# A change to a kernel

A Trainium2 kernel in raw Bass. Each change is traced through the code before it is run; then its result is given, and at the end why.

## The inputs

From the reference program:

~~~python
kernel_name = 'mk_adaln_d2_jaxref_r8_752cd1'
~~~

The reference program's inputs, by name, type and shape:

~~~text
L0_attn_x: float32 [4, 256, 256]
L0_attn_Wq: float32 [256, 2048]
L0_attn_Wk: float32 [256, 2048]
L0_attn_Wv: float32 [256, 2048]
L0_attn_Wz: float32 [256, 2048]
L0_attn_Wa: float32 [256, 16]
L0_attn_Wb: float32 [256, 16]
L0_attn_conv_q_w: float32 [2048, 4]
L0_attn_conv_k_w: float32 [2048, 4]
L0_attn_conv_v_w: float32 [2048, 4]
L0_attn_norm_w: float32 [2048]
L0_attn_Wout: float32 [2048, 256]
L0_ffn_lut: float32 [16]
L0_ffn_gate_idx: int32 [688, 256]
L0_ffn_up_idx: int32 [688, 256]
L0_ffn_down_idx: int32 [256, 688]
L0_c: float32 [4, 256]
L0_wmod: float32 [256, 1536]
L1_attn_wq_codes: float32 [256, 2048]
L1_attn_wq_scales: float32 [8, 2048]
L1_attn_bq: float32 [2048]
L1_attn_wk_codes: float32 [256, 2048]
L1_attn_wk_scales: float32 [8, 2048]
L1_attn_bk: float32 [2048]
L1_attn_wv_codes: float32 [256, 2048]
L1_attn_wv_scales: float32 [8, 2048]
L1_attn_bv: float32 [2048]
L1_attn_wo_codes: float32 [2048, 256]
L1_attn_wo_scales: float32 [64, 256]
L1_attn_bo: float32 [256]
L1_ffn_norm_w: float32 [256]
L1_ffn_gate_w: float32 [32, 256]
L1_ffn_w13: float32 [32, 256, 256]
L1_ffn_w2: float32 [32, 128, 256]
L1_ffn_shared_gate_w: float32 [256, 128]
L1_ffn_shared_up_w: float32 [256, 128]
L1_ffn_shared_down_w: float32 [128, 256]
L1_c: float32 [4, 256]
L1_wmod: float32 [256, 1536]
~~~

## The kernel

This version passes the check below. Parts that the changes do not touch are left out, as marked.

~~~python
from contextlib import ExitStack
import concourse.bass as bass
from concourse import mybir
ALU = mybir.AluOpType
ACT = mybir.ActivationFunctionType
AX = mybir.AxisListType
F32 = mybir.dt.float32
I32 = mybir.dt.int32
U32 = mybir.dt.uint32
P = 128
B, S, D = 4, 256, 256
T = B * S
KC = D // P
NT = T // P
H, HD, TAPS = 16, 128, 4
PAD = TAPS - 1
BAND = T + B * PAD
INTER, LUT = 688, 16
MT = -(-INTER // P)
# ... lines 20 to 25 stand in the diff
EW = 3 * D
# ... lines 27 to 33 stand in the diff
    ctx = ExitStack()
    named = {}
    def sg(name):
        if name not in named:
            named[name] = ctx.enter_context(nc.semaphore(name))
# ... lines 39 to 45 stand in the diff
        return ctx.enter_context(nc.sbuf_tensor(name, [P, cols], dt))[:, :]
    with ctx:
        psum = ctx.enter_context(nc.psum_tensor("psum", [P, 8 * 512], F32))[:, :]
        def bank(i, n=512):
            return psum[:, i * 512:i * 512 + n]
        x_t, h_t, G = sb("x_t", KC * T), sb("h_t", KC * T), sb("G", H * T)
        cst, par_in = sb("cst", C_ALL), sb("par_in", M_ALL)
        lut_w = sb("lut_w", LUTC)
        ident, ones, inv_d = cst[:, C_ID:C_ID + P], cst[:, C_ONE:C_ONE + P], cst[:, C_INV:C_INV + P]
# ... lines 55 to 66 stand in the diff
        stat, rstd, neg_half = few(NT), few(NT), few(2 * NT)
        ct = [few(KC * B), few(KC * B)]
# ... lines 69 to 78 stand in the diff
            for n in sizes:
                v.append(arena[:, o:o + n])
                o += n
# ... lines 82 to 97 stand in the diff
            T, T, T, T, T, T, 512, 512, 4 * 512, QKV, QKV, QKV, QKV, QKV, QKV, H * D, H * D)
        q_sb, k_sb, v_sb, prob, code, scl, w1 = [q0, q1], [k0, k1], [v0, v1], [p0, p1], [code0, code1], [scl0, scl1], [w10, w11]
        (xr, we0, we1, cb0, cb1, sg0, sg1, aa0, aa1, ov, code_t, oh, lg, ex, mk, eqs, pos, tot, m8, mi, mif) = carve(
# ... lines 101 to 107 stand in the diff
            return v.rearrange("p (b s) -> p b s", b=B)
        def by_tile(v, n=P):
            return v.rearrange("p (i t) -> p i t", t=n)
        def over_cols(v, n):
            return v.unsqueeze(2).broadcast_to([P, v.shape[1], n])
        def over_tiles(v, n):
            return v.unsqueeze(1).broadcast_to([P, n, v.shape[1]])
# ... lines 115 to 117 left out
        SA, CA, GA, SB_, CB, GB = range(6)
        block = ctx.enter_context(nc.Block())
        def mean_pe(pe, tag):
            for n in range(2):
                for k in range(KC):
# ... lines 123 to 135 stand in the diff
                i = nc.tensor.matmul(bank(4 + n), ones, ln_b[:, n * 512:n * 512 + 512], start=True, stop=True)
            i.then_inc(norm(tag, "spread")[0], 1)
        def square_act(act, tag, src, ready):
            act.wait_ge(*norm(*ready))
            nc.scalar.activation(ln_sq, src, ACT.Square).then_inc(norm(tag, "sq")[0], 1)
        def centre_dve(dve, tag):
            dve.wait_ge(*norm(tag, "mean"))
            for k in range(KC):
# ... lines 144 to 151 stand in the diff
                .then_inc(norm(tag, "diag")[0], 1)
        def rstd_pool(pool, tag):
            pool.wait_ge(*norm(tag, "stat"))
            nc.gpsimd.tensor_tensor(rstd, stat, neg_half[:, 0:NT], ALU.pow).then_inc(norm(tag, "rstd")[0], 1)
        def modulate_dve(dve, tag, l, w_shift, w_scale):
            dve.wait_ge(*norm(tag, "spread"))
            for k in range(KC):
                i = nc.vector.tensor_tensor(chunk(ln_c, k), chunk(ln_c, k), psum[:, 4 * 512:4 * 512 + T], ALU.mult)
            i.then_inc(norm(tag, "scaled")[0], 1)
            dve.wait_ge(*norm(tag, "scaled"))
            for k in range(KC):
                for b in range(B):
                    c = slice(k * T + b * S, k * T + b * S + S)
                    i = nc.vector.tensor_scalar(h_t[:, c], ln_c[:, c], modv(l, w_scale, k, b), modv(l, w_shift, k, b),
                                                ALU.mult, ALU.add)
            i.then_inc(norm(tag, "out")[0], 1)
        def layer_norm_dve(dve, tag, l, w_shift, w_scale):
            centre_dve(dve, tag)
            stat_dve(dve, tag, 1e-5)
            diag_dve(dve, tag)
            modulate_dve(dve, tag, l, w_shift, w_scale)
        def layer_norm_pe(pe, tag):
            mean_pe(pe, tag)
            var_pe(pe, tag)
            spread_pe(pe, tag)
# ... lines 177 to 185 left out
        def slot(i):
            return psum[:, i * T:i * T + T]
# ... lines 188 to 206 left out
        def since(h, n):
            return not isinstance(h, int) or h >= n
        def evens(h):
            return min(h + 1, H) if isinstance(h, int) else h + 1
        @block.sync
# ... lines 212 to 251 stand in the diff
                turn(2 * i, i, 0, True)
# ... lines 253 to 261 stand in the diff
                sp.dma_start(code[par], a["qkv_codes"][h]).then_inc(sg(f"a1_w{par}"), 16)
# ... lines 263 to 271 left out
            with sp.Fori(0, H // 2 - 1) as i:
                for par in range(2):
                    sp.wait_ge(sg("a1_wmul"), 2 * i + par + 1)
# ... lines 275 to 290 stand in the diff
            load_e(NE - 1, 0)
            for k in range(KC):
                sp.wait_ge(sg("y_out"), k + 1)
                sp.dma_start(out[:, k * T:(k + 1) * T], chunk(x_t, k)).then_inc(sg("out_written"), 16)
# ... lines 295 to 302 stand in the diff
                        i = nc.tensor.matmul(bank(6 + l)[:, f * B:f * B + B],
                                             wmod[l][:, k * 6 * D + f * P:k * 6 * D + f * P + P],
                                             ct[l][:, k * B:k * B + B], start=(k == 0), stop=(k == KC - 1))
# ... lines 306 to 312 stand in the diff
                for k in range(KC):
# ... lines 314 to 329 left out
            def turn(h, hh, par, st):
                def w(j, k):
                    return wh[par][:, (j * KC + k) * P:(j * KC + k) * P + P]
                if 1 in st:
                    pe.wait_ge(sg(f"a0_w{par}"), 16 * (hh + 1))
                    if since(h, 1):
                        pe.wait_ge(sg("a0_silu_v"), h)
# ... lines 337 to 342 stand in the diff
                    for i in range(NT):
                        t = nc.tensor.transpose(s_block(i), sz[par][:, i * P:i * P + P], ident)
                    t.then_inc(sg("a0_gT"), 1)
                if 1 in st:
# ... lines 347 to 359 stand in the diff
                    for i in range(NT):
# ... lines 361 to 378 left out
                if 1 in st:
# ... lines 380 to 389 stand in the diff
                    pe.wait_ge(sg("a0_v_tok"), h)
                    pe.wait_ge(sg("a0_silu_z"), evens(h))
# ... lines 392 to 399 left out
                    m.then_inc(sg("a0_o"), 1)
# ... lines 401 to 407 stand in the diff
                        for h in range(H):
# ... lines 409 to 412 left out
            spread_pe(pe, "r0")
# ... lines 414 to 420 stand in the diff
                for o in range(KC):
# ... lines 422 to 425 left out
            for m in range(MT):
# ... lines 427 to 429 left out
                project(slot(0), lambda k: lut_w[:, k * INTER + m * P:k * INTER + m * P + r], r).then_inc(sg("f_g"), 1)
# ... lines 431 to 523 left out
            nc.tensor.matmul(bank(2)[:, 0:NT * E], ones, mk, start=True, stop=True).then_inc(sg("moe_count"), 1)
            pe.wait_ge(sg("moe_oh"), 1)
            for t in range(NT):
                i = nc.tensor.matmul(bank(3)[0:1, 0:E], tok_id[:, t:t + 1], oh[:, t * E:t * E + E], start=(t == 0), stop=(t == NT - 1))
# ... lines 528 to 540 stand in the diff
                    for n in range(2):
                        for k in range(KC):
# ... lines 543 to 549 stand in the diff
                        i = nc.tensor.matmul(bank(4 + 2 * m + n), we[par][:, 2 * D + m * P:2 * D + m * P + P],
                                             aa[par][:, n * 512:n * 512 + 512], start=first, stop=last, skip_group_check=True)
# ... lines 552 to 566 stand in the diff
            for l in range(2):
                nc.scalar.activation(ct[l], ct[l], ACT.Silu).then_inc(sg("silu_c"), 1)
# ... lines 569 to 571 left out
            nc.scalar.activation(b_sb, psum[0:H, 2 * 512:2 * 512 + T], ACT.Copy).then_inc(sg("b_sb"), 1)
            def turn(h, hh, par, st):
                def cw(w, j):
                    return par_in[:, bass.ds(M_CW + (w * H + h) * TAPS + j, 1)]
                def silu_and_tap(w, s, dst):
# ... lines 577 to 584 left out
                            act.wait_ge(sg("a0_vT"), h - 1)
# ... lines 586 to 591 stand in the diff
                    if not since(h, 1):
# ... lines 593 to 595 left out
                if 3 in st:
                    act.wait_ge(sg("a0_gT"), h - 1)
                    nc.scalar.activation(G[:, bass.ds((h - 2) * T, T)], psum[:, 4 * 512:4 * 512 + T], ACT.Copy,
                                         scale=par_in[:, bass.ds(M_NW + h - 2, 1)]).then_inc(sg("a0_gT_sb"), 1)
                if 1 in st:
                    silu_and_tap(1, "k", ck)
                    silu_and_tap(2, "v", cv[par])
                    for s in "qk":
# ... lines 604 to 606 left out
                        nc.scalar.activation(sqr[s], c_[s], ACT.Square).then_inc(sg("a0_sq_" + s), 1)
# ... lines 608 to 610 left out
                    nc.scalar.activation(sz[par], slot(1), ACT.Silu).then_inc(sg("a0_silu_z"), 1)
                    act.wait_ge(sg("a0_ab"), h + 1)
                    nc.scalar.activation(gate, gate, ACT.Tanh, scale=0.5).then_inc(sg("a0_tanh"), 1)
                if 2 in st:
# ... lines 615 to 625 stand in the diff
            square_act(act, "n1", ln_c, ("n1", "centred"))
            for m in range(MT):
# ... lines 628 to 631 left out
                nc.scalar.activation(gsb[0:r, :], slot(0)[0:r, :], ACT.Silu).then_inc(sg("f_silu"), 1)
            square_act(act, "n2", ln_c, ("n2", "centred"))
            def turn1(h, hh, par, st):
                old = 1 - par
                def expo(b):
# ... lines 637 to 642 left out
                    for i in range(2):
                        e = nc.scalar.activation(prob[b % 2][:, i * S:i * S + S], bank(4 + b % 2)[:, i * S:i * S + S], ACT.Exp,
                                                 bias=nmax[:, 2 * b + i:2 * b + i + 1], scale=SCALE,
                                                 accum_out=rsum[:, 2 * b + i:2 * b + i + 1])
# ... lines 647 to 678 left out
            def expert(e, par):
# ... lines 680 to 682 left out
                nc.scalar.activation(sgl[par], slot(0), ACT.Silu).then_inc(sg("moe_silu"), 1)
# ... lines 684 to 687 left out
                expert(2 * i + 1, 1)
# ... lines 689 to 695 stand in the diff
                nc.vector.tensor_copy(mod[l], bank(6 + l)[:, 0:6 * n]).then_inc(done, 1)
# ... lines 697 to 713 left out
                i.then_inc(done, 1)
# ... lines 715 to 726 stand in the diff
                    for j in range(1, TAPS):
                        if j > 1:
                            dve.wait_ge(sg("a0_conv_" + s), 3 * h + j - 1)
                        nc.vector.scalar_tensor_tensor(by_batch(dst), by_batch(u[s])[:, :, j:j + S],
# ... lines 731 to 786 stand in the diff
                i = nc.vector.tensor_tensor(chunk(ln_c, k), slot(k), rb, ALU.mult)
# ... lines 788 to 927 left out
            dve.wait_ge(sg("moe_down"), NE)
            nc.vector.tensor_tensor(ln_c, psum[:, 4 * 512:8 * 512], h_t, ALU.add).then_inc(sg("y3"), 1)
            dve.wait_ge(sg("y3"), 1)
            residual_dve(dve, "y_out", 1, GB, ln_c)
# ... lines 932 to 940 stand in the diff
            i.then_inc(sg("pads"), 1)
            pool.wait_ge(sg("a_sb"), 1)
            pool.wait_ge(sg("in_cst"), 16)
            def turn(h, hh, par, st):
                def blocks(t):
                    return by_tile(t[:, 0:T])
                def seams(t):
# ... lines 948 to 963 stand in the diff
                    pool.wait_ge(sg("a0_b"), 16 * (h + 1))
                    nc.gpsimd.tensor_tensor(seams(gate), by_batch(gate[:, 0:T])[:, :, P:P + PAD],
                                            over_cols(a_head.rearrange("p (b j) -> p b j", j=2)[:, :, 0], PAD),
                                            ALU.mult).then_inc(sg("a0_ab_seam"), 1)
                    pool.wait_ge(sg("a0_ab_seam"), h + 1)
                    nc.gpsimd.tensor_tensor(blocks(gate), blocks(gate), over_cols(a_head, P), ALU.mult).then_inc(sg("a0_ab"), 1)
                    for j, s in enumerate("qk"):
                        pool.wait_ge(sg("a0_conv_" + s), 3 * h + 3)
                        if since(h, 1):
# ... lines 973 to 1010 stand in the diff
            rstd_pool(pool, "n2")
            def weights(h, par, hh):
                pool.wait_ge(sg(f"a1_w{par}"), 80 * (hh + 1))
                if since(h, 2):
                    pool.wait_ge(sg("a1_v"), h - 1)
                nc.gpsimd.tensor_tensor(w1[par], code[par], scl[par], ALU.mult).then_inc(sg("a1_wmul"), 1)
# ... lines 1017 to 1028 left out
def kernel(**inputs):
# ... lines 1030 to 1033 left out
    def rows(w):
        return np.ascontiguousarray(w.reshape(-1, P, w.shape[1]).transpose(1, 0, 2)).reshape(P, -1)
    def heads(ws):
        return np.ascontiguousarray(np.stack([w.reshape(KC, P, H, HD) for w in ws]).transpose(3, 2, 0, 1, 4)).reshape(H, P, -1)
# ... lines 1038 to 1040 left out
    d_, s_ = np.arange(P), np.arange(S)
# ... lines 1042 to 1045 left out
    cst = np.concatenate([
# ... lines 1047 to 1053 stand in the diff
    down = np.zeros((MT * P, D), np.int32)
# ... lines 1055 to 1062 left out
    arrays = {
# ... lines 1064 to 1067 left out
        "par_in": np.concatenate(
            [x[f"L0_attn_conv_{j}_w"].reshape(H, P, TAPS).transpose(1, 0, 2).reshape(P, -1) for j in "qkv"]
            + [per_head(x["L0_attn_norm_w"]), rows(x["L0_attn_Wa"]), rows(x["L0_attn_Wb"])]
# ... lines 1071 to 1077 stand in the diff
        "qkv_scales": np.ascontiguousarray(qkv_scales.transpose(3, 2, 0, 1, 4)).reshape(H, 4, QKV),
# ... lines 1079 to 1092 left out
~~~

## The check

Each version is built for the chip and then run in the instruction-level simulator with its race detector on. The run must end, and the outputs must be finite and agree with the reference within bounds. A version can fail by a data race, a semaphore race, a deadlock, NaN or inf, wrong values, a read of memory that it has not written, or a refusal by the build. The simulator fills memory that was never written with NaN and refuses most reads of bytes that still belong to an earlier tile. The race detector takes semaphore waits and drains, with what follows from them, as order. Queue order serves between TensorE's matmuls and transposes, except in the row-tile case below; on another engine it does not order a compute instruction's write after an earlier compute instruction's read, whatever the distance. It also counts as data races, when nothing orders them, two engines on one PSUM bank and 32-partition quadrant, reads included; two matmuls from different row tiles of one tiling mode into one bank and quadrant; and two Pool instructions in which different Q7 cores both read or both write the same 16 partitions, the cores being counted from each operand's start partition. A wait on an engine's compute instruction covers its earlier compute instructions. Most reads of SBUF or PSUM bytes last written under another tensor's name are refused, padding included.

## Change 1, to the kernel above

~~~diff
--- before.py
+++ after.py
@@ -20,6 +20,8 @@
 UPC = KC * INTER
 LUTC = 2 * UPC + MT * D
 LW = LUTC // H
+LTURN = LUT // 2
+LPRE = 4 * LW
 E, TOPK, CAP = 32, 4, 256
 NE = E + 1
 QKV = 3 * KC * P
@@ -27,7 +29,8 @@
 SCALE = float(HD) ** -0.5
 assert LW * H == LUTC and HD == P
 C_ID, C_ONE, C_INV, C_STRICT, C_MASK, C_SEAM, C_COS, C_SIN, C_IOTA, C_TOK = 0, 128, 256, 384, 512, 640, 643, 899, 1155, 1187
-C_ALL = 1195
+C_SEL = 1195
+C_ALL = C_SEL + 4 * NT - 1
 M_CW, M_NW, M_WA, M_WB, M_BQKV, M_BO, M_RMS, M_GW = 0, 192, 208, 240, 272, 320, 322, 324
 M_ALL = 324 + KC * E
 def build(nc, a, out, b_rows, code_rows):
@@ -39,7 +42,7 @@
         return named[name]
     def norm(tag, step):
         order = [t for t in ("n0", "r0", "n1", "n2", "n3", "n4")
-                 if t not in {"mean": "r0 n4", "centred": "r0 n4", "scaled": "r0 n4", "out": "r0 n4", "sq": "r0", "var": "r0"}
+                 if t not in {"mean": "r0 n4", "centred": "r0 n4", "scaled": "r0 n4", "out": "r0 n4", "sq": "r0", "var": "r0", "rows": "r0", "rows_sb": "r0"}
                  .get(step, "").split()]
         return sg("norm_" + step), order.index(tag) + 1
     def sb(name, cols, dt=F32):
@@ -55,12 +58,12 @@
         strict, mask, seam = cst[:, C_STRICT:C_STRICT + P], cst[:, C_MASK:C_MASK + P], cst[:, C_SEAM:C_SEAM + PAD]
         cos_t, sin_t = cst[:, C_COS:C_COS + S], cst[:, C_SIN:C_SIN + S]
         iota_e, tok_id = cst[:, C_IOTA:C_IOTA + E], cst[:, C_TOK:C_TOK + NT]
-        small = sb("small", 560)
+        small = sb("small", 680)
         used = [0]
         def few(n):
             v = small[:, used[0]:used[0] + n]
             used[0] += n
-            assert used[0] <= 560
+            assert used[0] <= 640
             return v
         mod = [few(6 * KC * B), few(6 * KC * B)]
         msgn, mabs = few(6 * KC * B), few(6 * KC * B)
@@ -69,10 +72,11 @@
         a_tok, a_head = few(H * NT), few(NT)
         ssq_s, rqk0, rqk1 = few(2 * NT), few(2 * NT), few(2 * NT)
         rqk = [rqk0, rqk1]
+        ss_all = few(H * NT)
         nmax, rsum, rinv = few(8), few(8), few(8)
         lut = few(LUT)
         a_star = few(2)
-        ARENA = 26256
+        ARENA = 24576
         arena = sb("arena", ARENA)
         def carve(*sizes, base=0):
             o, v = base, []
@@ -82,16 +86,19 @@
             assert o <= ARENA, o
             return v
         UW = B * (S + PAD)
-        (uq, uk, uv, cq, ck, cv0, cv1, swq, swk, qr, kr, sqq, sqk, sz0, sz1, gate, gm, A, v_tok, on, sqon, ssacc,
-         wh0, wh1, lidx, lt0, lt1, lacc) = carve(
-            UW, UW, UW, T, T, T, T, T, T, T, T, T, T, T, T, BAND, BAND, BAND, T, T, T, T,
-            4 * KC * P, 4 * KC * P, LW, LW, LW, LW)
+        (uq, uk, uv, cq, ck, cv0, cv1, swq, swk, qr, kr, sqq, sqk, sz0, sz1, gate, gm, A, v_tok, junk,
+         wh0, wh1, lidx, lt_all, lacc, rows_sb) = carve(
+            UW, UW, UW, T, T, T, T, T, T, T, T, T, T, T, T, BAND, BAND, BAND, T, P,
+            4 * KC * P, 4 * KC * P, LW, LTURN * LW, LW, P)
         u, c_ = {"q": uq, "k": uk, "v": uv}, {"q": cq, "k": ck}
         sw, rot, sqr = {"q": swq, "k": swk}, {"q": qr, "k": kr}, {"q": sqq, "k": sqk}
-        cv, sz, wh, lt = [cv0, cv1], [sz0, sz1], [wh0, wh1], [lt0, lt1]
+        cv, sz, wh = [cv0, cv1], [sz0, sz1], [wh0, wh1]
+        lt = [lt_all[:, j * LW:j * LW + LW] for j in range(LTURN)]
         lidx_i = lidx.bitcast(I32)
         wmod = [G[:, 0:KC * 6 * D], G[:, KC * 6 * D:2 * KC * 6 * D]]
         b_sb = G[0:H, 2 * KC * 6 * D:2 * KC * 6 * D + T]
+        (pre_idx, pre_tmp) = carve(LPRE, LUT * LPRE, base=5 * T)
+        (post_idx, post_tmp) = carve(LPRE, LPRE, base=9 * T + H * D)
         ln_c, ln_sq, ln_b, wout, rb, gsb, hsb0, hsb1 = carve(KC * T, KC * T, T, H * D, T, T, T, T)
         hsb = [hsb0, hsb1]
         (q0, q1, k0, k1, v0, v1, p0, p1, pt_all, code0, code1, scl0, scl1, w10, w11, wo_c, wo_s) = carve(
@@ -101,7 +108,7 @@
             KC * T, EW, EW, T, T, T, T, T, T, T, T, NT * E, NT * E, NT * E, NT * E, NT * E, NT * E, NT * E,
             NT * 8, NT * 8, NT * 8, base=5 * T)
         we, code_b, sgl, aa = [we0, we1], [cb0, cb1], [sg0, sg1], [aa0, aa1]
-        t_star = small[0:1, 520:520 + NE].bitcast(I32)
+        t_star = small[0:1, 640:640 + NE].bitcast(I32)
         def chunk(t, k):
             return t[:, k * T:(k + 1) * T]
         def by_batch(v):
@@ -123,13 +130,18 @@
                     i = nc.tensor.matmul(bank(n), inv_d, x_t[:, k * T + n * 512:k * T + n * 512 + 512],
                                          start=(k == 0), stop=(k == KC - 1))
             i.then_inc(norm(tag, "mean")[0], 1)
+        def select(i):
+            return cst[:, C_SEL + 2 * NT - 1 - i:C_SEL + 4 * NT - 1 - i]
         def var_pe(pe, tag):
             pe.wait_ge(*norm(tag, "sq"))
             for t in range(NT):
                 for k in range(KC):
-                    i = nc.tensor.matmul(bank(2)[:, t:t + 1], ln_sq[:, k * T + t * P:k * T + t * P + P], inv_d[:, 0:1],
-                                         start=(k == 0), stop=(k == KC - 1))
-            i.then_inc(norm(tag, "var")[0], 1)
+                    i = nc.tensor.matmul(bank(2)[0:2 * NT, 0:P], select(t), ln_sq[:, k * T + t * P:k * T + t * P + P],
+                                         start=(t == 0 and k == 0), stop=(t == NT - 1 and k == KC - 1))
+            i.then_inc(norm(tag, "rows")[0], 1)
+            pe.wait_ge(*norm(tag, "rows_sb"))
+            nc.tensor.transpose(bank(3)[:, 0:2 * NT], ln_b[0:2 * NT, 0:P], ident[0:2 * NT, 0:2 * NT])\
+                .then_inc(norm(tag, "var")[0], 1)
         def spread_pe(pe, tag):
             pe.wait_ge(*norm(tag, "diag"))
             for n in range(2):
@@ -144,8 +156,10 @@
                 i = nc.vector.tensor_tensor(chunk(ln_c, k), chunk(x_t, k), psum[:, 0:T], ALU.subtract)
             i.then_inc(norm(tag, "centred")[0], 1)
         def stat_dve(dve, tag, eps):
+            dve.wait_ge(*norm(tag, "rows"))
+            nc.vector.tensor_copy(ln_b[0:2 * NT, 0:P], bank(2)[0:2 * NT, 0:P]).then_inc(norm(tag, "rows_sb")[0], 1)
             dve.wait_ge(*norm(tag, "var"))
-            nc.vector.tensor_scalar(stat, bank(2)[:, 0:NT], eps, None, ALU.add).then_inc(norm(tag, "stat")[0], 1)
+            nc.vector.tensor_scalar(stat, bank(3)[:, 0:NT], 1.0 / D, eps, ALU.mult, ALU.add).then_inc(norm(tag, "stat")[0], 1)
         def diag_dve(dve, tag):
             dve.wait_ge(*norm(tag, "rstd"))
             nc.vector.tensor_tensor(by_tile(ln_b), over_tiles(ident, NT), over_cols(rstd, P), ALU.mult)\
@@ -212,40 +226,42 @@
         def _(sp):
             sp.dma_start(ct[0], a["c0"]).then_inc(sg("in_c"), 16)
             sp.dma_start(ct[1], a["c1"]).then_inc(sg("in_c"), 16)
+            sp.dma_start(x_t, a["x"]).then_inc(sg("in_x"), 16)
             sp.dma_start(cst, a["cst"]).then_inc(sg("in_cst"), 16)
-            sp.dma_start(x_t, a["x"]).then_inc(sg("in_x"), 16)
             sp.dma_start(wmod[0], a["wmod0"]).then_inc(sg("in_wmod0"), 16)
             sp.dma_start(wmod[1], a["wmod1"]).then_inc(sg("in_wmod1"), 16)
             sp.dma_start(par_in, a["par_in"]).then_inc(sg("in_par"), 16)
             sp.dma_start(lut, a["lut"].broadcast_to([P, LUT])).then_inc(sg("in_lut"), 16)
+            sp.dma_start(pre_idx.bitcast(I32), a["idx_pre"]).then_inc(sg("idx_pre"), 16)
+            sp.wait_ge(*norm("n0", "out"))
+            sp.wait_ge(sg("lut_pre"), LUT - 1)
             sp.dma_start(lidx_i, a["idx"][0]).then_inc(sg("a0_idx"), 16)
-            sp.wait_ge(*norm("n0", "out"))
             for par in range(2):
                 sp.dma_start(wh[par], a["w_qkvz"][par]).then_inc(sg(f"a0_w{par}"), 16)
             sp.wait_ge(sg("b_sb"), 1)
             sp.dma_start(b_rows, b_sb).then_inc(sg("b_rows"), 16)
             sp.wait_ge(sg("b_rows"), 16)
-            def lut_out(h):
-                sp.wait_ge(sg("a0_lut_add"), LUT * (h + 1))
-                sp.dma_start(lut_w[:, bass.ds(h * LW, LW)], lacc).then_inc(sg("a0_lut_out"), 16)
+            def lut_out(h, hh):
+                sp.wait_ge(sg("a0_lut_add"), LTURN * (h + 1))
+                sp.dma_start(lut_w[:, bass.ds(LPRE + hh * LW, LW)], lacc).then_inc(sg("a0_lut_out"), 16)
             def turn(h, hh, par, ahead):
                 if since(h, 1):
-                    for s in "qk":
-                        sp.wait_ge(sg("a0_rope_" + s), 2 * h)
-                    sp.wait_ge(sg("a0_gm"), 4 * (h - 1) + 2)
+                    sp.wait_ge(sg("a0_gm"), h)
                 sp.dma_start(gate[:, 0:T], b_rows[bass.ds(h, 1), :].broadcast_to([P, T])).then_inc(sg("a0_b"), 16)
-                if since(h, 1):
-                    lut_out(h - 1)
                 for s in "qk":
+                    if since(h, 1):
+                        sp.wait_ge(sg("a0_rope_" + s), h)
                     sp.wait_ge(sg("a0_conv_" + s), 3 * h + 3)
                     sp.dma_start(sw[s][0:64, :], c_[s][64:128, :]).then_inc(sg("a0_sw_" + s), 16)
                     sp.dma_start(sw[s][64:128, :], c_[s][0:64, :]).then_inc(sg("a0_sw_" + s), 16)
                 if ahead:
                     sp.wait_ge(sg("a0_z"), h + 1)
                     sp.dma_start(wh[par], a["w_qkvz"][h + 2]).then_inc(sg(f"a0_w{par}"), 16)
-                if ahead or par == 0:
-                    sp.wait_ge(sg("a0_lut_tmp"), LUT * (h + 1))
-                    sp.dma_start(lidx_i, a["idx"][h + 1]).then_inc(sg("a0_idx"), 16)
+                if par == 1:
+                    lut_out(h, hh)
+                    if ahead:
+                        sp.wait_ge(sg("a0_lut_tmp"), LTURN * (h + 1))
+                        sp.dma_start(lidx_i, a["idx"][hh + 1]).then_inc(sg("a0_idx"), 16)
             turn(0, 0, 0, True)
             turn(1, 0, 1, True)
             with sp.Fori(1, H // 2 - 1) as i:
@@ -253,9 +269,8 @@
                 turn(2 * i + 1, i, 1, True)
             turn(H - 2, H // 2 - 1, 0, False)
             turn(H - 1, H // 2 - 1, 1, False)
-            lut_out(H - 1)
             sp.wait_ge(sg("a0_gT_sb"), H)
-            sp.wait_ge(sg("a0_on"), H)
+            sp.dma_start(post_idx.bitcast(I32), a["idx_post"]).then_inc(sg("idx_post"), 16)
             sp.dma_start(wout, a["w_out"]).then_inc(sg("in_wout"), 16)
             sp.wait_ge(*norm("n2", "out"))
             def load1(h, par):
@@ -275,16 +290,23 @@
                     load1(2 * i + par + 2, par)
             sp.wait_ge(sg("moe_codeT"), 1)
             sp.dma_start(code_rows, code_t[0:NE, :]).then_inc(sg("code_rows"), 16)
+            def load_up(e, par):
+                sp.dma_start(we[par][:, 0:2 * D], a["w_moe"][e][:, 0:2 * D]).then_inc(sg(f"moe_w13_{par}"), 16)
+            def load_down(e, par):
+                sp.dma_start(we[par][:, 2 * D:EW], a["w_moe"][e][:, 2 * D:EW]).then_inc(sg(f"moe_w2_{par}"), 16)
             for e in range(2):
-                sp.dma_start(we[e], a["w_moe"][e]).then_inc(sg(f"moe_w{e}"), 16)
+                load_up(e, e)
+                load_down(e, e)
             sp.wait_ge(sg("code_rows"), 16)
             for e in range(2):
                 sp.dma_start(code_b[e], code_rows[e:e + 1, :].broadcast_to([P, T])).then_inc(sg(f"moe_c{e}"), 16)
             def load_e(e, par):
+                sp.wait_ge(sg("moe_u"), e - 1)
+                load_up(e, par)
                 sp.wait_ge(sg("moe_act"), 2 * (e - 1))
                 sp.dma_start(code_b[par], code_rows[bass.ds(e, 1), :].broadcast_to([P, T])).then_inc(sg(f"moe_c{par}"), 16)
                 sp.wait_ge(sg("moe_down"), e - 1)
-                sp.dma_start(we[par], a["w_moe"][e]).then_inc(sg(f"moe_w{par}"), 16)
+                load_down(e, par)
             with sp.Fori(1, NE // 2) as i:
                 load_e(2 * i, 0)
                 load_e(2 * i + 1, 1)
@@ -295,8 +317,8 @@
             sp.wait_ge(sg("out_written"), 16 * KC)
         @block.tensor
         def _(pe):
-            pe.wait_ge(sg("silu_c"), 2)
-            for l in range(2):
+            def modulation(l):
+                pe.wait_ge(sg("silu_c"), 2)
                 pe.wait_ge(sg(f"in_wmod{l}"), 16)
                 for f in range(6 * KC):
                     for k in range(KC):
@@ -306,7 +328,11 @@
                 i.then_inc(sg("mod_ps"), 1)
             pe.wait_ge(sg("in_x"), 16)
             pe.wait_ge(sg("in_cst"), 16)
-            layer_norm_pe(pe, "n0")
+            mean_pe(pe, "n0")
+            modulation(0)
+            var_pe(pe, "n0")
+            modulation(1)
+            spread_pe(pe, "n0")
             pe.wait_ge(*norm("n0", "out"))
             pe.wait_ge(sg("in_par"), 16)
             for t in range(NT):
@@ -337,6 +363,12 @@
                     if since(h, 2):
                         pe.wait_ge(sg("a0_v_tok"), h - 1)
                     project(slot(0), lambda k: w(0, k), P).then_inc(sg("a0_q"), 1)
+                if 2 in st:
+                    pe.wait_ge(sg("a0_rows_sb"), h)
+                    if since(h, 2):
+                        pe.wait_ge(sg("a0_ssq_s"), h - 1)
+                    nc.tensor.transpose(bank(7)[:, P:P + 2 * NT], rows_sb[0:2 * NT, :], ident[0:2 * NT, 0:2 * NT])\
+                        .then_inc(sg("a0_ssqT"), 1)
                 if 3 in st:
                     pe.wait_ge(sg("a0_g"), h - 1)
                     pe.wait_ge(sg("a0_A"), h - 1)
@@ -347,13 +379,14 @@
                     if since(h, 1):
                         pe.wait_ge(sg("a0_silu_z"), h)
                     if since(h, 2):
-                        pe.wait_ge(sg("a0_on"), h - 1)
+                        pe.wait_ge(sg("a0_g"), h - 1)
+                        pe.wait_ge(sg("a0_sqo"), h - 1)
                     project(slot(1), lambda k: w(1, k), P).then_inc(sg("a0_k"), 1)
                     pe.wait_ge(sg("a0_silu_q"), h + 1)
                     project(slot(0), lambda k: w(2, k), P).then_inc(sg("a0_v"), 1)
                 if 2 in st:
-                    pe.wait_ge(sg("a0_rope_q"), 2 * h)
-                    pe.wait_ge(sg("a0_rope_k"), 2 * h)
+                    pe.wait_ge(sg("a0_rope_q"), h)
+                    pe.wait_ge(sg("a0_rope_k"), h)
                     if since(h, 2):
                         pe.wait_ge(sg("a0_gT_sb"), h - 1)
                         pe.wait_ge(sg("a0_A"), h - 1)
@@ -380,10 +413,11 @@
                     for j, s in enumerate("qk"):
                         pe.wait_ge(sg("a0_sq_" + s), h + 1)
                         if since(h, 1) and j == 0:
-                            pe.wait_ge(sg("a0_ssq_s"), h)
+                            pe.wait_ge(sg("a0_rows_sb"), h)
                         for i in range(NT):
-                            m = nc.tensor.matmul(bank(7)[:, j * NT + i:j * NT + i + 1], sqr[s][:, i * P:i * P + P],
-                                                 ones[:, 0:1], start=True, stop=True)
+                            n = j * NT + i
+                            m = nc.tensor.matmul(bank(7)[0:2 * NT, 0:P], select(n), sqr[s][:, i * P:i * P + P],
+                                                 start=(n == 0), stop=(n == 2 * NT - 1))
                     m.then_inc(sg("a0_ssq"), 1)
                 if 2 in st:
                     pe.wait_ge(sg("a0_A"), h)
@@ -401,7 +435,7 @@
             turns0(pe, turn)
             pe.wait_ge(sg("in_wout"), 16)
             pe.wait_ge(sg("a0_gT_sb"), H)
-            pe.wait_ge(sg("a0_on"), H)
+            pe.wait_ge(sg("a0_sqo"), H)
             def out_project(w):
                 for m in range(KC):
                     for n in range(2):
@@ -414,7 +448,9 @@
             pe.wait_ge(sg("x1"), 1)
             layer_norm_pe(pe, "n1")
             pe.wait_ge(*norm("n1", "out"))
-            pe.wait_ge(sg("a0_lut_out"), 16 * H)
+            pe.wait_ge(sg("lut_pre"), LUT - 1)
+            pe.wait_ge(sg("a0_lut_out"), 16 * (H // 2))
+            pe.wait_ge(sg("lut_post"), 2 * LUT - 1)
             def down(m):
                 r = min(P, INTER - m * P)
                 pe.wait_ge(sg("f_h"), m + 1)
@@ -528,13 +564,13 @@
             i.then_inc(sg("moe_star_ps"), 1)
             pe.wait_ge(sg("moe_code"), 1)
             for t in range(NT):
-                i = nc.tensor.transpose(bank(4)[0:E, 0:P] if False else psum[0:E, 4 * 512 + t * P:4 * 512 + t * P + P],
+                i = nc.tensor.transpose(psum[0:E, 4 * 512 + t * P:4 * 512 + t * P + P],
                                         ex[:, t * E:t * E + E], ident)
             i.then_inc(sg("moe_codeT_ps"), 1)
             pe.wait_ge(sg("moe_codeT"), 1)
             pe.wait_ge(sg("moe_star"), 1)
             def up_e(e, par, hh):
-                pe.wait_ge(sg(f"moe_w{par}"), 16 * (hh + 1))
+                pe.wait_ge(sg(f"moe_w13_{par}"), 16 * (hh + 1))
                 for j, (ready, done) in enumerate((("moe_silu", "moe_g"), ("moe_gu", "moe_u"))):
                     if since(e, 1):
                         pe.wait_ge(sg(ready), e)
@@ -543,7 +579,8 @@
                             i = nc.tensor.matmul(slot(j)[:, n * 512:n * 512 + 512], we[par][:, k * D + j * P:k * D + j * P + P],
                                                  xr[:, k * T + n * 512:k * T + n * 512 + 512], start=(k == 0), stop=(k == KC - 1))
                     i.then_inc(sg(done), 1)
-            def down_e(e, par, first=False, last=False):
+            def down_e(e, par, hh, first=False, last=False):
+                pe.wait_ge(sg(f"moe_w2_{par}"), 16 * (hh + 1))
                 pe.wait_ge(sg("moe_act"), 2 * (e + 1))
                 for m in range(KC):
                     for n in range(2):
@@ -552,15 +589,15 @@
                 i.then_inc(sg("moe_down"), 1)
             up_e(0, 0, 0)
             up_e(1, 1, 0)
-            down_e(0, 0, first=True)
+            down_e(0, 0, 0, first=True)
             with pe.Fori(1, NE // 2) as i:
                 up_e(2 * i, 0, i)
-                down_e(2 * i - 1, 1)
+                down_e(2 * i - 1, 1, i - 1)
                 up_e(2 * i + 1, 1, i)
-                down_e(2 * i, 0)
+                down_e(2 * i, 0, i)
             up_e(NE - 1, 0, NE // 2)
-            down_e(NE - 2, 1)
-            down_e(NE - 1, 0, last=True)
+            down_e(NE - 2, 1, NE // 2 - 1)
+            down_e(NE - 1, 0, NE // 2, last=True)
         @block.scalar
         def _(act):
             act.wait_ge(sg("in_c"), 32)
@@ -586,6 +623,7 @@
                     elif since(h, 1):
                         act.wait_ge(sg("a0_sw_" + s), 32 * h)
                         act.wait_ge(sg("a0_rc_" + s), h)
+                        act.wait_ge(sg("a0_sq_" + s), h)
                     nc.scalar.activation(by_batch(dst), by_batch(u[s])[:, :, 0:S], ACT.Copy, scale=cw(w, 0))\
                         .then_inc(sg("a0_tap_" + s), 1)
                 if 1 in st:
@@ -615,11 +653,17 @@
                     act.wait_ge(sg("a0_vT"), h)
                     if since(h, 2):
                         act.wait_ge(sg("a0_o"), h - 1)
-                    nc.scalar.activation(v_tok, slot(0), ACT.Copy).then_inc(sg("a0_v_tok"), 1)
-                    act.wait_ge(sg("a0_on"), h)
-                    if since(h, 2):
-                        act.wait_ge(sg("a0_ss"), h - 1)
-                    nc.scalar.activation(sqon, on, ACT.Square).then_inc(sg("a0_sqon"), 1)
+                    act.wait_ge(sg("a0_rqk"), h)
+                    for i in range(NT):
+                        c = slice(i * P, i * P + P)
+                        m = nc.scalar.activation(v_tok[:, c], slot(0)[:, c], ACT.Copy,
+                                                 scale=rqk[1 - par][:, NT + i:NT + i + 1])
+                    m.then_inc(sg("a0_v_tok"), 1)
+                    act.wait_ge(sg("a0_o"), h)
+                    for i in range(NT):
+                        m = nc.scalar.activation(junk, slot(1)[:, i * P:i * P + P], ACT.Square, scale=rqk[1 - par][:, i:i + 1],
+                                                 accum_out=ss_all[:, bass.ds((h - 1) * NT + i, 1)])
+                    m.then_inc(sg("a0_sqo"), 1)
             turns0(act, turn)
             act.wait_ge(*norm("r0", "spread"))
             nc.scalar.activation(rb, psum[:, 4 * 512:4 * 512 + T], ACT.Copy).then_inc(sg("rms_sb"), 1)
@@ -689,7 +733,7 @@
             expert(NE - 1, 0)
         @block.vector
         def _(dve):
-            for l in range(2):
+            def modulation(l):
                 dve.wait_ge(sg("mod_ps"), l + 1)
                 n = KC * B
                 done = sg(f"mod{l}")
@@ -715,12 +759,21 @@
                 dve.wait_ge(done, 4)
             dve.wait_ge(sg("in_x"), 16)
             dve.wait_ge(sg("in_cst"), 16)
-            layer_norm_dve(dve, "n0", 0, SA, CA)
+            centre_dve(dve, "n0")
+            modulation(0)
+            stat_dve(dve, "n0", 1e-5)
+            diag_dve(dve, "n0")
+            dve.wait_ge(sg("in_lut"), 16)
+            dve.wait_ge(sg("idx_pre"), 16)
+            for j in range(LUT):
+                nc.vector.tensor_scalar(pre_tmp[:, j * LPRE:j * LPRE + LPRE], pre_idx.bitcast(I32), float(j), lut[:, j:j + 1],
+                                        ALU.is_equal, ALU.mult).then_inc(sg("pre_tmp"), 1)
+            modulate_dve(dve, "n0", 0, SA, CA)
+            modulation(1)
             dve.wait_ge(sg("ab_ps"), 1)
             nc.vector.tensor_copy(a_tok.rearrange("p (h i) -> p h i", i=NT),
                                   bank(0)[:, 0:NT * H].rearrange("p (i h) -> p h i", h=H)).then_inc(sg("a_sb"), 1)
             dve.wait_ge(sg("in_par"), 16)
-            dve.wait_ge(sg("in_lut"), 16)
             def turn(h, hh, par, st):
                 def conv(w, s, dst):
                     dve.wait_ge(sg("a0_tap_" + s), h + 1)
@@ -731,56 +784,76 @@
                                                        par_in[:, bass.ds(M_CW + (w * H + h) * TAPS + j, 1)],
                                                        by_batch(dst), ALU.mult, ALU.add).then_inc(sg("a0_conv_" + s), 1)
                 def rope(s):
-                    dve.wait_ge(sg("a0_sw_" + s), 32 * (h + 1))
-                    nc.vector.tensor_tensor(by_batch(sw[s]), by_batch(sw[s]), over_tiles(sin_t, B), ALU.mult)\
-                        .then_inc(sg("a0_rope_" + s), 1)
-                    dve.wait_ge(sg("a0_rope_" + s), 2 * h + 1)
-                    dve.wait_ge(sg("a0_rc_" + s), h + 1)
+                    dve.wait_ge(sg("a0_rs_" + s), h + 1)
                     nc.vector.tensor_tensor(rot[s], rot[s], sw[s], ALU.add).then_inc(sg("a0_rope_" + s), 1)
                 def look(js):
                     for j in js:
-                        if j == 0:
-                            dve.wait_ge(sg("a0_idx"), 16 * (h + 1))
-                        if since(h, 1) or j >= 2:
-                            dve.wait_ge(sg("a0_lut_add"), LUT * h + j - 1)
-                        nc.vector.tensor_scalar(lt[j % 2], lidx_i, float(j), lut[:, j:j + 1], ALU.is_equal, ALU.mult)\
+                        if j == 0 and par == 0:
+                            dve.wait_ge(sg("a0_idx"), 16 * (hh + 1))
+                        if j == 0 and since(h, 1):
+                            dve.wait_ge(sg("a0_lut_add"), LTURN * h)
+                        n = par * LTURN + j
+                        nc.vector.tensor_scalar(lt[j], lidx_i, float(n), lut[:, n:n + 1], ALU.is_equal, ALU.mult)\
                             .then_inc(sg("a0_lut_tmp"), 1)
+                def seams(t):
+                    return t[:, T:BAND].rearrange("p (b j) -> p b j", j=PAD)
+                if 2 in st:
+                    dve.wait_ge(sg("a0_tanh"), h)
+                    nc.vector.scalar_tensor_tensor(by_tile(gm[:, 0:T]), by_tile(gate[:, 0:T]), 1.0, over_tiles(mask, NT),
+                                                   ALU.add, ALU.mult)
+                    nc.vector.scalar_tensor_tensor(seams(gm), seams(gate), 1.0, over_tiles(seam, B), ALU.add, ALU.mult)\
+                        .then_inc(sg("a0_gm"), 1)
                 if 1 in st:
                     conv(0, "q", cq)
-                    look(range(0, 4))
+                    look(range(0, LTURN // 2))
+                if 2 in st:
+                    dve.wait_ge(sg("a0_ssqT"), h)
+                    if since(h, 2):
+                        dve.wait_ge(sg("a0_rqk"), h - 1)
+                    nc.vector.tensor_scalar(ssq_s, bank(7)[:, P:P + 2 * NT], 1e-24, None, ALU.max).then_inc(sg("a0_ssq_s"), 1)
+                if 1 in st:
                     conv(1, "k", ck)
                 if 2 in st:
                     dve.wait_ge(sg("a0_S"), h)
-                    dve.wait_ge(sg("a0_gm"), 4 * h)
+                    dve.wait_ge(sg("a0_gm"), h)
                     if since(h, 2):
                         dve.wait_ge(sg("a0_o"), h - 1)
                     nc.vector.tensor_tensor(A, psum[:, 4 * 512:4 * 512 + BAND], gm, ALU.mult).then_inc(sg("a0_A"), 1)
                 if 1 in st:
-                    look(range(4, 8))
                     conv(2, "v", cv[par])
                     rope("q")
-                    look(range(8, 12))
+                    look(range(LTURN // 2, LTURN))
                     rope("k")
                     dve.wait_ge(sg("a0_ssq"), h + 1)
                     if since(h, 1):
-                        dve.wait_ge(sg("a0_rqk"), h)
-                    nc.vector.tensor_scalar(ssq_s, bank(7)[:, 0:2 * NT], 1e-24, None, ALU.max).then_inc(sg("a0_ssq_s"), 1)
+                        dve.wait_ge(sg("a0_ssqT"), h)
+                    nc.vector.tensor_copy(rows_sb[0:2 * NT, :], bank(7)[0:2 * NT, 0:P]).then_inc(sg("a0_rows_sb"), 1)
                 if 2 in st:
                     dve.wait_ge(sg("a0_o"), h)
-                    dve.wait_ge(sg("a0_rqk"), h)
-                    if since(h, 2):
-                        dve.wait_ge(sg("a0_sqon"), h - 1)
-                        dve.wait_ge(sg("a0_g"), h - 1)
-                    nc.vector.tensor_tensor(by_tile(on), by_tile(slot(1)), over_cols(rqk[1 - par][:, 0:NT], P), ALU.mult)\
-                        .then_inc(sg("a0_on"), 1)
-                if 1 in st:
-                    look(range(12, 16))
+                    dve.wait_ge(sg("a0_silu_z"), h)
+                    for i in range(NT):
+                        c = slice(i * P, i * P + P)
+                        m = nc.vector.scalar_tensor_tensor(sz[1 - par][:, c], slot(1)[:, c], rqk[1 - par][:, i:i + 1],
+                                                           sz[1 - par][:, c], ALU.mult, ALU.mult)
+                    m.then_inc(sg("a0_g"), 1)
             turns0(dve, turn)
-            dve.wait_ge(sg("a0_ss"), H)
-            nc.vector.tensor_reduce(stat, by_tile(ssacc), AX.X, ALU.add).then_inc(sg("rms_sum"), 1)
+            dve.wait_ge(sg("a0_sqo"), H)
+            nc.vector.tensor_reduce(stat, ss_all.rearrange("p (h i) -> p i h", i=NT), AX.X, ALU.add).then_inc(sg("rms_sum"), 1)
             dve.wait_ge(sg("rms_sum"), 1)
             nc.vector.tensor_scalar(stat, stat, 1.0 / (H * HD), 1e-6, ALU.mult, ALU.add).then_inc(norm("r0", "stat")[0], 1)
             diag_dve(dve, "r0")
+            dve.wait_ge(sg("idx_post"), 16)
+            tail, n = lut_w[:, LUTC - LPRE:LUTC], 0
+            for j in range(LUT):
+                if n:
+                    dve.wait_ge(sg("lut_post"), n)
+                nc.vector.tensor_scalar(post_tmp if j else tail, post_idx.bitcast(I32), float(j), lut[:, j:j + 1],
+                                        ALU.is_equal, ALU.mult).then_inc(sg("lut_post"), 1)
+                n += 1
+                if j:
+                    dve.wait_ge(sg("lut_post"), n)
+                    nc.vector.tensor_tensor(tail, tail, post_tmp, ALU.add).then_inc(sg("lut_post"), 1)
+                    n += 1
             dve.wait_ge(sg("a0_out"), 1)
             dve.wait_ge(sg("rms_sb"), 1)
             for k in range(KC):
@@ -932,9 +1005,15 @@
         @block.gpsimd
         def _(pool):
             nc.gpsimd.memset(neg_half, -0.5).then_inc(sg("half"), 1)
-            nc.gpsimd.memset(small[0:1, 520:520 + NE].bitcast(I32), 0).then_inc(sg("star_zero"), 1)
+            nc.gpsimd.memset(small[0:1, 640:640 + NE].bitcast(I32), 0).then_inc(sg("star_zero"), 1)
             pool.wait_ge(sg("half"), 1)
             rstd_pool(pool, "n0")
+            for j in range(1, LUT):
+                pool.wait_ge(sg("pre_tmp"), j + 1)
+                if j > 1:
+                    pool.wait_ge(sg("lut_pre"), j - 1)
+                nc.gpsimd.tensor_tensor(lut_w[:, 0:LPRE], pre_tmp[:, 0:LPRE] if j == 1 else lut_w[:, 0:LPRE],
+                                        pre_tmp[:, j * LPRE:j * LPRE + LPRE], ALU.add).then_inc(sg("lut_pre"), 1)
             pool.wait_ge(*norm("n0", "out"))
             for s in "qkv":
                 i = nc.gpsimd.memset(by_batch(u[s])[:, :, 0:PAD], 0.0)
@@ -948,16 +1027,22 @@
                     return t[:, T:BAND].rearrange("p (b j) -> p b j", j=PAD)
                 def add(js):
                     for j in js:
-                        if j == 0:
+                        if j == 0 and par == 0:
                             continue
-                        pool.wait_ge(sg("a0_lut_tmp"), LUT * h + j + 1)
-                        if j == 1:
+                        pool.wait_ge(sg("a0_lut_tmp"), LTURN * h + j + 1)
+                        if j == 1 and par == 0:
                             if since(h, 1):
-                                pool.wait_ge(sg("a0_lut_out"), 16 * h)
+                                pool.wait_ge(sg("a0_lut_out"), 16 * hh)
                             nc.gpsimd.tensor_tensor(lacc, lt[0], lt[1], ALU.add).then_inc(sg("a0_lut_add"), 2)
                         else:
-                            pool.wait_ge(sg("a0_lut_add"), LUT * h + j)
-                            nc.gpsimd.tensor_tensor(lacc, lacc, lt[j % 2], ALU.add).then_inc(sg("a0_lut_add"), 1)
+                            pool.wait_ge(sg("a0_lut_add"), LTURN * h + j)
+                            nc.gpsimd.tensor_tensor(lacc, lacc, lt[j], ALU.add).then_inc(sg("a0_lut_add"), 1)
+                if 2 in st:
+                    pool.wait_ge(sg("a0_ssq_s"), h)
+                    if since(h, 2):
+                        pool.wait_ge(sg("a0_g"), h - 1)
+                        pool.wait_ge(sg("a0_sqo"), h - 1)
+                    nc.gpsimd.tensor_tensor(rqk[1 - par], ssq_s, neg_half, ALU.pow).then_inc(sg("a0_rqk"), 1)
                 if 1 in st:
                     nc.gpsimd.tensor_copy(a_head, a_tok[:, bass.ds(h * NT, NT)]).then_inc(sg("a0_a"), 1)
                     pool.wait_ge(sg("a0_a"), h + 1)
@@ -973,38 +1058,10 @@
                             pool.wait_ge(sg("a0_S"), h)
                         nc.gpsimd.tensor_tensor(by_batch(rot[s]), by_batch(c_[s]), over_tiles(cos_t, B), ALU.mult)\
                             .then_inc(sg("a0_rc_" + s), 1)
-                        add(range(4 * j, 4 * j + 4))
-                    pool.wait_ge(sg("a0_tanh"), h + 1)
-                    if since(h, 1):
-                        pool.wait_ge(sg("a0_A"), h)
-                    nc.gpsimd.tensor_tensor(blocks(gm), blocks(gate), over_tiles(mask, NT), ALU.mult).then_inc(sg("a0_gm"), 1)
-                    nc.gpsimd.tensor_tensor(seams(gm), seams(gate), over_tiles(seam, B), ALU.mult).then_inc(sg("a0_gm"), 1)
-                    pool.wait_ge(sg("a0_gm"), 4 * h + 2)
-                    nc.gpsimd.tensor_tensor(blocks(gm), blocks(gm), over_tiles(mask, NT), ALU.add)
-                    nc.gpsimd.tensor_tensor(seams(gm), seams(gm), over_tiles(seam, B), ALU.add).then_inc(sg("a0_gm_add"), 1)
-                    add(range(8, 12))
-                    pool.wait_ge(sg("a0_ssq_s"), h + 1)
-                    if since(h, 2):
-                        pool.wait_ge(sg("a0_on"), h - 1)
-                    nc.gpsimd.tensor_tensor(rqk[par], ssq_s, neg_half, ALU.pow).then_inc(sg("a0_rqk"), 1)
-                    pool.wait_ge(sg("a0_rqk"), h + 1)
-                    pool.wait_ge(sg("a0_gm_add"), h + 1)
-                    rk = rqk[par][:, NT:2 * NT]
-                    nc.gpsimd.tensor_tensor(blocks(gm), blocks(gm), over_cols(rk, P), ALU.mult).then_inc(sg("a0_gm"), 1)
-                    nc.gpsimd.tensor_tensor(seams(gm), seams(gm), over_cols(rk.rearrange("p (b j) -> p b j", j=2)[:, :, 0], PAD),
-                                            ALU.mult).then_inc(sg("a0_gm"), 1)
-                if 2 in st:
-                    pool.wait_ge(sg("a0_on"), h)
-                    pool.wait_ge(sg("a0_silu_z"), h)
-                    nc.gpsimd.tensor_tensor(sz[1 - par], sz[1 - par], on, ALU.mult).then_inc(sg("a0_g"), 1)
-                    pool.wait_ge(sg("a0_sqon"), h)
-                    if not since(h, 2):
-                        nc.gpsimd.tensor_copy(ssacc, sqon).then_inc(sg("a0_ss"), 1)
-                    else:
-                        pool.wait_ge(sg("a0_ss"), h - 1)
-                        nc.gpsimd.tensor_tensor(ssacc, ssacc, sqon, ALU.add).then_inc(sg("a0_ss"), 1)
-                if 1 in st:
-                    add(range(12, 16))
+                        pool.wait_ge(sg("a0_sw_" + s), 32 * (h + 1))
+                        nc.gpsimd.tensor_tensor(by_batch(sw[s]), by_batch(sw[s]), over_tiles(sin_t, B), ALU.mult)\
+                            .then_inc(sg("a0_rs_" + s), 1)
+                        add(range(j * LTURN // 2, (j + 1) * LTURN // 2))
             turns0(pool, turn)
             rstd_pool(pool, "r0")
             rstd_pool(pool, "n1")
@@ -1047,7 +1104,8 @@
         np.eye(P), np.ones((P, P)), np.full((P, P), 1.0 / D), lag > 0,
         ((lag >= 0) & (lag < TAPS)) * (0.5 * SCALE), (seam_lag < TAPS) * (0.5 * SCALE),
         np.cos(np.concatenate([ang, ang])), np.concatenate([-np.sin(ang), np.sin(ang)]),
-        np.tile(np.arange(E), (P, 1)), d_[:, None] + P * np.arange(NT)[None, :]], axis=1).astype(f)
+        np.tile(np.arange(E), (P, 1)), d_[:, None] + P * np.arange(NT)[None, :],
+        np.tile(np.arange(4 * NT - 1) == 2 * NT - 1, (P, 1))], axis=1).astype(f)
     idx = np.zeros((P, LUTC), np.int32)
     idx[:, 0:UPC] = rows(x["L0_ffn_gate_idx"].T)
     idx[:, UPC:2 * UPC] = rows(x["L0_ffn_up_idx"].T)
@@ -1071,7 +1129,8 @@
             + [per_head(x[f"L1_attn_b{j}"]) for j in "qkv"]
             + [x["L1_attn_bo"].reshape(KC, P).T, x["L1_ffn_norm_w"].reshape(KC, P).T, rows(x["L1_ffn_gate_w"].T)], axis=1),
         "lut": x["L0_ffn_lut"].reshape(1, LUT),
-        "idx": np.ascontiguousarray(idx.reshape(P, H, LW).transpose(1, 0, 2)),
+        "idx_pre": idx[:, 0:LPRE], "idx_post": idx[:, LUTC - LPRE:],
+        "idx": idx[:, LPRE:LUTC - LPRE].reshape(P, H // 2, LW).transpose(1, 0, 2),
         "w_qkvz": heads([x[f"L0_attn_W{j}"] for j in "qkvz"]),
         "w_out": rows(x["L0_attn_Wout"]),
         "qkv_codes": heads([x[f"L1_attn_w{j}_codes"] for j in "qkv"]),
~~~

### Trace

1. Hunks, in order.
- Constants: `LTURN`=8, `LPRE`=1072 (`LW`=268, `LUTC`=4288); `C_ALL`=1226.
- `norm`: steps `rows`, `rows_sb`, without r0.
- `small` 680, `ss_all` (128), `t_star` at 640.
- `ARENA` 24576; new `junk`, `lt_all`, `rows_sb`, `pre_*`, `post_*`.
- `var_pe`/`stat_dve`: `select` matmuls into bank 2, copy to `ln_b`, transpose into bank 3.
- SP: `idx_pre`, `idx_post`, `lut_out` on odd heads, new waits for `gate` and `sw`, split MoE loads.
- PE: modulation interleaved with n0; transpose into `bank(7)[:, 128:144]`; sums into `bank(7)[0:16, 0:128]`; `a0_on` waits become `a0_g`/`a0_sqo`; new LUT and MoE waits.
- ACT: scaled `v_tok`; Square of `slot(1)` into `junk`/`ss_all`.
- DVE: `pre_tmp`, `gm`, `ssq_s`, `rows_sb`, `sz` update from `slot(1)`, LUT tail.
- Pool: `lut_pre` sums, `rqk` in stage 2, sine multiply; `gm`/`ssacc` blocks removed.
- Host: selector columns, three index arrays.

2. Space. `few` totals 96+96+32+16+136+48+128+24+16+2=594 ≤ 640; `t_star` ends at 673 ≤ 680. The first carve is 3108+12288+3108+1024+128+2048+268+2144+268+128=24512 ≤ 24576. `pre_tmp` ends at 5120+1072+17152=23344, `post_tmp` at 15456, the attention carve at 22016, the MoE carve at 18880. SBUF changes by +31+120−1680 columns, a decrease. About ten more semaphores are named; the total cannot be formed from the printed lines.

3. Norm path. `select(i)` starts at `C_SEL+15-i`, and the one stands at `C_SEL+15`, so it falls in column i. Row t of bank 2 collects tile t; rows 8 to 15 receive zeros, so all of `[0:16, 0:128]` is written. The chain is `rows` (PE) → `rows_sb` (DVE) → `var` (PE) → `stat`. `diag_dve` rewrites `ln_b` after `rstd`, which follows the transpose that read it. The factor `1.0 / D` replaces `inv_d`. During n0, modulation uses banks 6 and 7 and the norm uses banks 0 to 5. Can the order lock? PE runs mean, mod 0, rows, then waits for `rows_sb`; DVE runs centre, mod 0, then the copy. No cycle forms. The n4 code is left out.

4. Arena aliases. `pre_tmp` (6192 to 23344) covers `cv1` through `lt[5]`. SP has `sp.wait_ge(sg("lut_pre"), LUT - 1)` before the `lidx`, `wh` and `gate` DMAs; Pool increments 15 times, the last after `pre_tmp` reaches 16. PE's first projection waits on `a0_w0`, and DVE's `look` on `a0_idx`, so the head loop follows. `post_idx` (13312 to 14384) covers the end of `sqk`, `sz0` and the start of `sz1`; it loads after `a0_gT_sb` = 16, which follows the last transposes of `sz`. Those wait on `a0_g` = 16, itself after `a0_o` = 16, so the dropped `a0_on` wait before `wout` is also covered.

5. LUT counts. An even head adds 2+6=8 to `a0_lut_add`, an odd head 8. At h=1, `look` j=0 waits for 8 before reusing `lt`, Pool j=0 waits for `a0_lut_tmp` 9 and `a0_lut_add` 8, and `lut_out(1, 0)` waits for 16. At h=2, Pool waits for `a0_lut_out` 16 and DVE for `a0_idx` 32. At h=15, hh=7 writes columns 2948 to 3216 = `LUTC - LPRE`. `lut_post` counts 1+15·2=31 = `2 * LUT - 1`. The three pieces cover `lut_w`.

6. `gm`, `gate`, `sw`. DVE rewrites `gm` in turn h after its own read for `A` in turn h−1. In turn h−1 DVE waited on `a0_o` h−1, and PE's o matmuls wait on `a0_A`, which orders the pair. SP's `gate` load waits on `a0_gm` h, raised by the second reader. `a0_rope_*` now counts one per head, and SP and PE wait for h. `rs_s` comes after `rc_s` on Pool, so the removed `a0_rc` wait is covered.

7. Bank 7, turn h=1. PE's transpose raises `a0_ssqT` = 1, and DVE then reads `bank(7)[:, P:P + 2 * NT]` on all partitions and raises `a0_ssq_s`. Later in the same turn PE writes `bank(7)[0:2 * NT, 0:P]`, quadrant 0 of that bank. Its waits for j=0 are `a0_sq_q` 2 and `a0_rows_sb` 1; the old `pe.wait_ge(sg("a0_ssq_s"), h)` is gone. `a0_rows_sb` 1 comes from turn 0. On DVE, `conv(0, "q", cq)` stands before the `ssq_s` read, so a chain through the q convolution does not cover it. The Trainium skill, "PSUM — Partial Sum Buffer", states that disjoint columns of one bank and quadrant still collide. Lines 361 to 378 and 604 to 606 are left out, so this is a probable conflict, not a settled one.

8. `slot(1)` = banks 2 and 3, stage 2, h=1. PE raises `a0_o` = 1.
ACT: `act.wait_ge(sg("a0_o"), h)`, then eight `activation(junk, slot(1)[:, i * P:i * P + P], ACT.Square, ...)`, raising `a0_sqo`.
DVE: `dve.wait_ge(sg("a0_o"), h)`, `dve.wait_ge(sg("a0_silu_z"), h)`, then eight `scalar_tensor_tensor(sz[1 - par][:, c], slot(1)[:, c], ...)`, raising `a0_g`.
Does either wait for the other? ACT's stage 2 waits are `a0_vT`, `a0_o` and `a0_rqk`. `a0_rqk` 1 follows `a0_ssq_s` 1, and `a0_o` 1 follows `a0_A` 1; both stand earlier on DVE than the `sz` update. DVE's `a0_silu_z` 1 comes from turn 0, and `a0_o` 1 follows `a0_v_tok` 1, which precedes the Squares on ACT. DVE's only wait on `a0_sqo` stands after `turns0`. Inside the turns, the waits on `a0_g` and `a0_sqo` by PE and Pool use h−1 and hold back later turns only. In the earlier version DVE alone read the o result and ACT squared `on` in SBUF. Now both engines start from the same increment and read blocks 0 to 3 in bank 2 and 4 to 7 in bank 3, over all four quadrants. The check counts two engines on one bank and quadrant as a race, reads included. Both blocks are fully printed, and the pair recurs for h=1 to 16.

9. Remaining places. DVE reads `rqk[1 - par]` with its `a0_rqk` wait removed; `a0_rqk` → `a0_v_tok` → `a0_o` orders it. Pool's rewrite of `rqk` waits on `a0_g` and `a0_sqo` h−1. `ss_all` columns 0 to 127 are each written once before `a0_sqo` = 16. The eight writes to `junk` have no wait between them; a complaint there would also be a data race. MoE: `load_up(2, 0)` waits on `moe_u` 1, the end of expert 0's up matmuls; `down_e(31, 1, 15)` waits for 256 from 16 loads, and `down_e(32, 0, 16)` for 272 from 17. No GpSimd or DMA operand lies in PSUM, and each DVE instruction has at most one PSUM input.

10. Weighing. Space, counts and aliases close, and no printed operand is illegal. The bank 7 conflict of step 7 would be met first, in turn 1, but depends on lines left out. The ACT and DVE reads of banks 2 and 3 in step 8 lack an ordering on every schedule and are met at the end of the same turn. Both are the same kind of fault. The forecast is a data race in the form of a PSUM bank conflict.

Verdict before the run: it fails with a data race (chance of passing: 4 in 100).

### Result

The version failed with a data race.

~~~text
PsumBankConflict: PSUM bank conflict (core 0): PE WRITE(psum) and the earlier DVE READ(psum) both use PSUM bank 7, partitions 0-31, and nothing orders them: the earlier instruction is DVE instruction #84 and engine PE is only synchronized with DVE instructions through #79.
Prior Instruction I-2499 : DVE TensorScalarPtr wait:S[a0_ssqT]>=1 out=[dt.float32@small_set+376:[[680, 128], [1, 16]]] in=[dt.float32@psum_set+3712:[[4096, 128], [1, 16]], 0.000000000000000000000001] op0=AluOpType.max reverse0=False op1=AluOpType.bypass reverse1=False apply_transpose=False is_tensor_scalar_addr=False is_scalar_tensor_tensor=False is_tensor_tensor_scan=False negate_second_output=False  update:S[a0_ssq_s]++1
Current Instruction I-574 :  PE Matmult wait:S[a0_rows_sb]>=1 out=[dt.float32@psum_set+3584:[[4096, 16], [1, 128]]] in=[dt.float32@arena_set+11300:[[24576, 128], [1, 128]], dt.float32@cst_set+1210:[[1226, 128], [1, 16]]] start_tensor_calc=True stop_tensor_calc=False tile_size=(128, 32) tile_position=(0, 0) 
~~~

## Trying a fix

Step 7 found it: with only `a0_rows_sb` counted, PE I-574 may write bank 7 beside DVE #84, the `ssq_s` read. PE's sums must wait for `a0_ssq_s`. Step 8's pair on `slot(1)` needs an order too: the Squares behind `a0_g`.

~~~diff
--- before.py
+++ after.py
@@ -415,4 +415,5 @@
                         if since(h, 1) and j == 0:
                             pe.wait_ge(sg("a0_rows_sb"), h)
+                            pe.wait_ge(sg("a0_ssq_s"), h)
                         for i in range(NT):
                             n = j * NT + i
@@ -661,4 +662,5 @@
                     m.then_inc(sg("a0_v_tok"), 1)
                     act.wait_ge(sg("a0_o"), h)
+                    act.wait_ge(sg("a0_g"), h)
                     for i in range(NT):
                         m = nc.scalar.activation(junk, slot(1)[:, i * P:i * P + P], ACT.Square, scale=rqk[1 - par][:, i:i + 1],
~~~

DVE raises `a0_ssq_s` h before it needs the turn's new sums, so PE's wait closes bank 7 without a cycle. DVE raises `a0_g` h from `a0_o` h and `a0_silu_z` h, and waits on no same-turn Square, so ACT's wait closes banks 2 and 3. No count or space changes. What remains is the unordered rewriting of `junk`, and the lines left out, which may hide another race. A pass is more likely than not. Chance of passing: 68 in 100.

The patched version failed with a data race.

~~~text
RaceCondition: Single-core race (core 0)
WRITE(arena) without proper synchronization with prior op WRITE(arena) which is Activation instruction #33, but this WRITE is only synchronized with Activation instructions through #32.
Prior Instruction I-1824 : ACT Activation wait:S[a0_g]>=1 out=[dt.float32@arena_set+19528:[[24576, 128], [1, 128]], dt.float32@small_set+424:[[680, 128], [1, 1]]] in=[dt.float32@psum_set+1024:[[4096, 128], [1, 128]], 0, dt.float32@small_set+392:[[680, 128], [1, 1]], 0] func=ActivationFunctionType.Square 
Current Instruction I-1825 : ACT Activation out=[dt.float32@arena_set+19528:[[24576, 128], [1, 128]], dt.float32@small_set+425:[[680, 128], [1, 1]]] in=[dt.float32@psum_set+1152:[[4096, 128], [1, 128]], 0, dt.float32@small_set+393:[[680, 128], [1, 1]], 0] func=ActivationFunctionType.Square 
~~~

### A second try, on top of the first

The first fault is gone: the run passes the bank 7 writes and reaches the Squares behind `a0_g`, where a fault hidden before shows. ACT I-1825 writes arena columns 19528 to 19655, just written by I-1824, ACT #33, and is synchronized with ACT only through #32. Both are Squares of one turn, i=0 and i=1; their `ss_all` columns, 424 and 425, differ, but both write all of `junk`. The change introduced this P-wide scratch for eight blocks, as step 9 noted. A repair must order the writes or separate them. Seven waits a turn would need a new count, so `junk` becomes T wide with one block per Square, and `ARENA` grows by 896. Across turns PE's `a0_sqo` wait before the k projection already orders a block's rewriting. Other printed `range(NT)` loops on ACT and DVE write disjoint slices.

~~~diff
--- before.py
+++ after.py
@@ -77,5 +77,5 @@
         lut = few(LUT)
         a_star = few(2)
-        ARENA = 24576
+        ARENA = 25472
         arena = sb("arena", ARENA)
         def carve(*sizes, base=0):
@@ -89,5 +89,5 @@
         (uq, uk, uv, cq, ck, cv0, cv1, swq, swk, qr, kr, sqq, sqk, sz0, sz1, gate, gm, A, v_tok, junk,
          wh0, wh1, lidx, lt_all, lacc, rows_sb) = carve(
-            UW, UW, UW, T, T, T, T, T, T, T, T, T, T, T, T, BAND, BAND, BAND, T, P,
+            UW, UW, UW, T, T, T, T, T, T, T, T, T, T, T, T, BAND, BAND, BAND, T, T,
             4 * KC * P, 4 * KC * P, LW, LTURN * LW, LW, P)
         u, c_ = {"q": uq, "k": uk, "v": uv}, {"q": cq, "k": ck}
@@ -664,5 +664,5 @@
                     act.wait_ge(sg("a0_g"), h)
                     for i in range(NT):
-                        m = nc.scalar.activation(junk, slot(1)[:, i * P:i * P + P], ACT.Square, scale=rqk[1 - par][:, i:i + 1],
+                        m = nc.scalar.activation(junk[:, i * P:i * P + P], slot(1)[:, i * P:i * P + P], ACT.Square, scale=rqk[1 - par][:, i:i + 1],
                                                  accum_out=ss_all[:, bass.ds((h - 1) * NT + i, 1)])
                     m.then_inc(sg("a0_sqo"), 1)
~~~

The eight Squares of a turn now write disjoint blocks, and turn h+1 reaches them only after PE waited for `a0_sqo` h, so no write meets an unordered one. The first carve ends at 25408, within 25472, and the arena stays below its earlier 26256. Buffers behind `junk` move up 896 columns, changing aliases with `pre_tmp` and the attention carve; the waits of step 4 still cover them. A race in later, left-out code remains the chief risk. Chance of passing: 72 in 100.

The patched version passed the check.

The run confirms the whole patched version under the check, not on a chip. The patch cures both bank conflicts; `junk` is read by no printed line, so widening it only satisfies the check's order. The `a0_g` wait also orders DVE and ACT accesses to different banks of `slot(1)`, which the rule does not ask for. "`ss_all` columns, 424 and 425" are columns of `small`. In a turn without stage 1, likely the last, Pool's `a0_sqo` wait before `rqk`, not PE's, orders `junk`. Step 4 gives no wait for the attention carve, although the second try says so; SP's printed wait on `norm("n2", "out")` stands before those loads, and how it follows the head loop rests partly on lines left out.

## Why change 1 failed

The rule for both bank pairs stands in the first message and in the Trainium skill, "PSUM — Partial Sum Buffer": two engines must be kept apart per bank and quadrant, not per address. Before the change `pe.wait_ge(sg("a0_ssq_s"), h)` guarded bank 7, and DVE alone read the o result in `slot(1)`.

The second message gives the rule for `junk`: a later ScalarE write to the same bytes also needs an order after the earlier one. The passing kernel wrote `sqon` once a turn, in one instruction.

The wait on `a0_ssq_s` is on the reading instruction itself, and it covers DVE's earlier `rows_sb` copy. On a chip an overlap in time would raise `PSUM_COLLISION`, and the read could return wrong data; not run.

The trace in hindsight. Step 7 named the first reported pair and the lost wait, and step 10 ranked it first. Step 7 held the conflict open because of left-out lines; the message settles that nothing in them orders the pair. Step 4 (`a0_g` = 16) and step 8 ("h=1 to 16") rest on the left-out `turns0`.

Step 9's doubt about the eight writes to `junk` was borne out: the second run failed on it, and the patched version gives each Square its own columns.

Step 8's ACT and DVE reads of `slot(1)` were never reported by a run, because the first try ordered them before any run reached them. Its case rests on the printed waits and the check's rule. The patched version puts all of ACT's Squares after DVE's reads; no run tested that hunk alone.

To carry over. When a change puts a second result into other columns of a PSUM bank, or moves a PSUM read to another pipeline stage or engine, list every engine's access per bank and quadrant. Check that each access is ordered, directly or through a chain of waits, after the other engine's earlier accesses to that bank and quadrant, not only those to its own columns. When one instruction becomes a loop, check its scratch output too: blocks that share it need an order or columns of their own.
